# A change to a kernel

A Trainium2 kernel in Tile for eight cores. Each change is traced through the code before it is run; then its result is given, and at the end why.

## The inputs

From the reference program:

~~~python
kernel_name = 'mk_xattn_seq_d1_seqx_r2_d9de99'
~~~

The reference program's inputs, by name, type and shape, before any split over the cores:

~~~text
x: bfloat16 [16, 512, 1024]
ctx_2048: bfloat16 [16, 512, 1024]
L0_xattn_theta_w: bfloat16 [256, 512]
L0_xattn_theta_b: bfloat16 [256]
L0_xattn_phi_w: bfloat16 [256, 512]
L0_xattn_phi_b: bfloat16 [256]
L0_xattn_g_w: bfloat16 [256, 512]
L0_xattn_g_b: bfloat16 [256]
L0_xattn_w_w: bfloat16 [512, 256]
L0_xattn_w_b: bfloat16 [512]
L0_xattn_bn_gamma: bfloat16 [512]
L0_xattn_bn_beta: bfloat16 [512]
L0_xattn_bn_mean: bfloat16 [512]
L0_xattn_bn_var: bfloat16 [512]
~~~

## The kernel

This version passes the check below.

~~~python
from concourse import bass, mybir
from concourse.libnrt import ArmIdentity, get_fabric
from concourse.masks import make_identity
BF = mybir.dt.bfloat16
F32 = mybir.dt.float32
ADD = mybir.AluOpType.add
MULT = mybir.AluOpType.mult
SUB = mybir.AluOpType.subtract
IDENT = mybir.ActivationFunctionType.Identity
N_ARMS = 128
PRE = "L0_xattn_"
def input_shard_spec():
    return {
        "x": (("core_a", "core_b", "hbm"), None, None),
        "ctx_2048": (("core_a", "core_b", "hbm"), None, None),
    }
def kernel(tc, ins, outs):
    nc = tc.nc
    x, ctx = ins["x"], ins["ctx_2048"]
    out = outs[0]
    W = {k: ins[PRE + k] for k in (
        "theta_w", "theta_b", "phi_w", "phi_b", "g_w", "g_b", "w_w", "w_b",
        "bn_gamma", "bn_beta", "bn_mean", "bn_var")}
    NB, C, N = x.shape
    CI = W["theta_w"].shape[0]
    KT = C // 128
    CT = CI // 128
    NT = N // 128
    NCH = 2
    OPC = KT // NCH
    arms = [ArmIdentity(k, n=N_ARMS) for k in range(N_ARMS)]
    pa_of = {a.logical: a.pa for a in arms}
    fabric = get_fabric()
    pid = nc.sync.partition_id()
    is0 = pid == 0
    from contextlib import ExitStack
    with ExitStack() as es:
        const = es.enter_context(tc.tile_pool(name="const", bufs=1))
        io = es.enter_context(tc.tile_pool(name="io", bufs=1))
        work = es.enter_context(tc.tile_pool(name="work", bufs=1))
        rpool = es.enter_context(tc.tile_pool(name="rpool", bufs=1))
        pgps = es.enter_context(tc.tile_pool(name="pgps", bufs=2, space=bass.MemoryType.PSUM))
        mps = es.enter_context(tc.tile_pool(name="mps", bufs=2, space=bass.MemoryType.PSUM))
        ops = es.enter_context(tc.tile_pool(name="ops", bufs=4, space=bass.MemoryType.PSUM))
        recv = {}
        for r in range(1, 8):
            for c in range(NB * NCH):
                recv[r, c] = rpool.tile([128, OPC, N], BF, name=f"recv_{r}_{c}")
        wnat = {}
        for k in ("phi_w", "g_w"):
            wnat[k] = const.tile([128, CT, C], BF, name=f"nat_{k}")
            nc.sync.dma_start(wnat[k][:], W[k].rearrange("(t p) c -> p t c", p=128))
        ctx_sb, x_sb = [], []
        for b in range(NB):
            ctx_sb.append([io.tile([128, KT, N // 2], BF, name=f"ctx_{b}_{h}") for h in range(2)])
            x_sb.append(io.tile([128, KT, N], BF, name=f"x_{b}"))
        def load_ctx(b):
            for h in range(2):
                nc.sync.dma_start(ctx_sb[b][h][:], ctx[b].rearrange("(k p) n -> p k n", p=128)[:, :, h * 512:(h + 1) * 512])
        def load_x(b):
            nc.sync.dma_start(x_sb[b][:], x[b].rearrange("(k p) n -> p k n", p=128))
        load_ctx(0)
        wnat["theta_w"] = const.tile([128, CT, C], BF, name="nat_theta_w")
        nc.sync.dma_start(wnat["theta_w"][:], W["theta_w"].rearrange("(t p) c -> p t c", p=128))
        wnat["w_w"] = const.tile([128, KT, CI], BF, name="nat_w_w")
        nc.sync.dma_start(wnat["w_w"][:], W["w_w"].rearrange("(t p) c -> p t c", p=128))
        load_x(0)
        load_ctx(1)
        load_x(1)
        vecs = ["theta_b", "w_b", "bn_gamma", "bn_beta", "bn_mean", "bn_var"]
        nrow = CT + 5 * KT
        small = const.tile([128, 128], BF, name="small")
        col = {}
        r0 = 0
        nc.gpsimd.memset(small[:], 0.0)
        for k in vecs:
            n = W[k].shape[0] // 128
            nc.scalar.dma_start(small[r0:r0 + n, :], W[k].rearrange("(t p) -> t p", p=128))
            col[k] = (r0, n)
            r0 += n
        biasrow = const.tile([128, 2 * CI], BF, name="biasrow")
        nc.scalar.dma_start(biasrow[:, 0:CI], W["phi_b"][:].partition_broadcast(128))
        nc.scalar.dma_start(biasrow[:, CI:2 * CI], W["g_b"][:].partition_broadcast(128))
        ident = const.tile([128, 128], BF, name="ident")
        make_identity(nc, ident[:])
        smt = const.tile([128, nrow], F32, name="smt")
        pt = ops.tile([128, 128], BF, name="pt_small", tag="ops")
        nc.tensor.transpose(pt[:], small[:], ident[:])
        nc.vector.tensor_copy(smt[:], pt[:, 0:nrow])
        def cols(k):
            a, n = col[k]
            return smt[:, a:a + n]
        s_sc = const.tile([128, KT], F32, name="s_sc")
        cst = const.tile([128, KT], F32, name="cst")
        s_n = const.tile([128, KT], F32, name="s_n")
        nc.vector.tensor_scalar(s_sc[:], cols("bn_var"), 1e-5, None, ADD)
        nc.scalar.activation(s_sc[:], s_sc[:], mybir.ActivationFunctionType.Sqrt)
        nc.vector.reciprocal(s_sc[:], s_sc[:])
        nc.vector.tensor_tensor(s_sc[:], s_sc[:], cols("bn_gamma"), MULT)
        nc.vector.tensor_tensor(cst[:], cols("w_b"), cols("bn_mean"), SUB)
        nc.vector.tensor_tensor(cst[:], cst[:], s_sc[:], MULT)
        nc.vector.tensor_tensor(cst[:], cst[:], cols("bn_beta"), ADD)
        nc.vector.tensor_scalar(s_n[:], s_sc[:], 1.0 / N, None, MULT)
        pgT = const.tile([128, KT, 2 * CI], BF, name="pgT")
        thT = const.tile([128, KT, CI], BF, name="thT")
        wwT = const.tile([128, CT, C], BF, name="wwT")
        wws = const.tile([128, KT, CI], BF, name="wws")
        def transpose_w(name, dst, off):
            for k in range(KT):
                p = ops.tile([128, CI], BF, name="ptw", tag="ops")
                for t in range(CT):
                    nc.tensor.transpose(p[:, t * 128:(t + 1) * 128], wnat[name][:, t, k * 128:(k + 1) * 128], ident[:])
                if k % 2:
                    nc.vector.tensor_copy(dst[:, k, off:off + CI], p[:])
                else:
                    nc.scalar.copy(dst[:, k, off:off + CI], p[:])
        transpose_w("phi_w", pgT, 0)
        transpose_w("g_w", pgT, CI)
        def late_weights():
            transpose_w("theta_w", thT, 0)
            for t in range(KT):
                nc.vector.tensor_scalar(wws[:, t, :], wnat["w_w"][:, t, :], s_n[:, t:t + 1], None, MULT)
            for k in range(CT):
                p = ops.tile([128, C], BF, name="ptww", tag="ops")
                for t in range(KT):
                    nc.tensor.transpose(p[:, t * 128:(t + 1) * 128], wws[:, t, k * 128:(k + 1) * 128], ident[:])
                nc.vector.tensor_copy(wwT[:, k, :], p[:])
        ob = {}
        with tc.collective(
            replica_groups=[list(range(8))],
            shared_outs=[t[:] for t in recv.values()],
            sems=7 * NB * NCH,
        ) as cc:
            sem = {rc: cc.sems[i] for i, rc in enumerate(recv)}
            def send(c):
                for arm in tc.SwitchCoreId([mybir.EngineType.Pool], n=N_ARMS):
                    r = arm.logical % 8
                    dst = pa_of[arm.logical - r]
                    if r == 0:
                        if c == 0:
                            cc.wait_entry_barrier(synchronizes=[])
                        for q in range(1, 8):
                            cc.wait_inc(sem[q, c], bin(fabric.get_dma_mask(
                                pa_of[arm.logical + q].rid, int(pa_of[arm.logical + q].se_id),
                                arm.pa.rid, int(arm.pa.se_id))).count("1"), acquire=[recv[q, c][:]])
                    else:
                        mask = fabric.get_dma_mask(arm.pa.rid, int(arm.pa.se_id), dst.rid, int(dst.se_id))
                        cc.remote_dma(recv[r, c][:], ob[c][:], remote_sem=sem[r, c],
                                      pid=dst.pnc, routing_id=dst.rid, dma_engine_mask=mask)
            def store(src, b, j):
                nc.sync.dma_start(
                    out[b, j * OPC * 128:(j + 1) * OPC * 128, :].rearrange("(t p) n -> p t n", p=128),
                    src, cond=is0)
            def batch(b):
                pg = []
                mt = [mps.tile([128, CI], F32, name=f"mt{t}", tag="mps") for t in range(CT)]
                def mt_step(j):
                    for t in range(CT):
                        nc.tensor.matmul(mt[t][:], pg[j][:, CI + t * 128:CI + (t + 1) * 128], pg[j][:, 0:CI],
                                         start=(j == 0), stop=(j == NT - 1))
                for j in range(NT):
                    p = pgps.tile([128, 2 * CI], F32, name="p_pg", tag="pg")
                    src = ctx_sb[b][j // 4]
                    jj = j % 4
                    for k in range(KT):
                        nc.tensor.matmul(p[:], src[:, k, jj * 128:(jj + 1) * 128], pgT[:, k, :],
                                         start=(k == 0), stop=(k == KT - 1))
                    t = work.tile([128, 2 * CI], BF, name=f"pg_{b}_{j}", tag=f"pg_{j}")
                    nc.vector.tensor_tensor(t[:], p[:], biasrow[:], ADD)
                    pg.append(t)
                    if j >= 2:
                        mt_step(j - 2)
                mt_step(NT - 2)
                mt_step(NT - 1)
                if b == 0:
                    late_weights()
                th = work.tile([128, CT, N], BF, name=f"th_{b}")
                for t in range(CT):
                    for h in range(2):
                        p = ops.tile([128, 512], F32, name="p_th", tag="ops")
                        for k in range(KT):
                            nc.tensor.matmul(p[:], thT[:, k, t * 128:(t + 1) * 128], x_sb[b][:, k, h * 512:(h + 1) * 512],
                                             start=(k == 0), stop=(k == KT - 1))
                        a, _ = col["theta_b"]
                        nc.scalar.activation(th[:, t, h * 512:(h + 1) * 512], p[:], IDENT, bias=smt[:, a + t:a + t + 1])
                mts = work.tile([128, CT, CI], BF, name=f"mts_{b}")
                for t in range(CT):
                    nc.scalar.copy(mts[:, t, :], mt[t][:])
                bt = work.tile([128, CT, C], BF, name=f"bt_{b}")
                for t in range(CT):
                    p = mps.tile([128, C], F32, name="p_bt", tag="mps")
                    for k in range(CT):
                        nc.tensor.matmul(p[:], mts[:, k, t * 128:(t + 1) * 128], wwT[:, k, :],
                                         start=(k == 0), stop=(k == CT - 1))
                    nc.scalar.copy(bt[:, t, :], p[:])
                for j in range(NCH):
                    c = b * NCH + j
                    o = work.tile([128, OPC, N], BF, name=f"ob_{c}")
                    ob[c] = o
                    for i in range(OPC):
                        ot = j * OPC + i
                        for h in range(2):
                            p = ops.tile([128, 512], F32, name="p_o", tag="ops")
                            for k in range(CT):
                                nc.tensor.matmul(p[:], bt[:, k, ot * 128:(ot + 1) * 128], th[:, k, h * 512:(h + 1) * 512],
                                                 start=(k == 0), stop=(k == CT - 1))
                            nc.vector.scalar_tensor_tensor(
                                o[:, i, h * 512:(h + 1) * 512], p[:], cst[:, ot:ot + 1],
                                x_sb[b][:, ot, h * 512:(h + 1) * 512], ADD, ADD)
                    send(c)
                    store(o[:], b, j)
            batch(0)
            for c in range(NCH):
                for r in range(1, 8):
                    store(recv[r, c][:], r * NB, c)
            batch(1)
            for c in range(NCH):
                for r in range(1, 8):
                    store(recv[r, NCH + c][:], r * NB + 1, c)
~~~

## The check

Each version is built for the chip and then run in the instruction-level simulator with its race detector on. The run must end, and the outputs must be finite and agree with the reference within bounds. A version can fail by a data race, a semaphore race, a deadlock, NaN or inf, wrong values, a read of memory that it has not written, or a refusal by the build. The simulator fills memory that was never written with NaN and refuses most reads of bytes that still belong to an earlier tile. Tile gives a tile its slot at its first write; tiles of one tag take their slots in the order in which the code first writes them, while other ready work may be reordered; a deadlock over slots is found when the kernel is built.

## Change 1, to the kernel above

~~~diff
--- before.py
+++ after.py
@@ -1,3 +1,4 @@
+from contextlib import ExitStack
 from concourse import bass, mybir
 from concourse.libnrt import ArmIdentity, get_fabric
 from concourse.masks import make_identity
@@ -7,13 +8,20 @@
 MULT = mybir.AluOpType.mult
 SUB = mybir.AluOpType.subtract
 IDENT = mybir.ActivationFunctionType.Identity
+SQRT = mybir.ActivationFunctionType.Sqrt
+POOL = mybir.EngineType.Pool
 N_ARMS = 128
 PRE = "L0_xattn_"
+PLAN = [
+    [0, 1, 2, 3],
+    [4, 5, 6, 7],
+    [8, 9, 10, 11],
+    [None, 12, 13, 14],
+    [None, 15, None, None],
+]
+ROUNDS = len(PLAN)
 def input_shard_spec():
-    return {
-        "x": (("core_a", "core_b", "hbm"), None, None),
-        "ctx_2048": (("core_a", "core_b", "hbm"), None, None),
-    }
+    return {}
 def kernel(tc, ins, outs):
     nc = tc.nc
     x, ctx = ins["x"], ins["ctx_2048"]
@@ -21,86 +29,96 @@
     W = {k: ins[PRE + k] for k in (
         "theta_w", "theta_b", "phi_w", "phi_b", "g_w", "g_b", "w_w", "w_b",
         "bn_gamma", "bn_beta", "bn_mean", "bn_var")}
-    NB, C, N = x.shape
+    B, C, N = x.shape
     CI = W["theta_w"].shape[0]
     KT = C // 128
     CT = CI // 128
-    NT = N // 128
-    NCH = 2
-    OPC = KT // NCH
+    H = N // 2
+    NT = H // 128
     arms = [ArmIdentity(k, n=N_ARMS) for k in range(N_ARMS)]
     pa_of = {a.logical: a.pa for a in arms}
     fabric = get_fabric()
+    def mask_to(src, dst):
+        return fabric.get_dma_mask(src.rid, int(src.se_id), dst.rid, int(dst.se_id))
     pid = nc.sync.partition_id()
-    is0 = pid == 0
-    from contextlib import ExitStack
+    is0 = nc.sync.snap(pid == 0)
+    pair = nc.sync.snap(pid >> 1)
+    half = nc.sync.snap((pid & 1) * H)
+    def chunks(r):
+        return [[0], [1], [2], [3]] if r == 0 else [[0, 1], [2, 3]]
     with ExitStack() as es:
         const = es.enter_context(tc.tile_pool(name="const", bufs=1))
         io = es.enter_context(tc.tile_pool(name="io", bufs=1))
-        work = es.enter_context(tc.tile_pool(name="work", bufs=1))
+        work = es.enter_context(tc.tile_pool(name="work", bufs=2))
         rpool = es.enter_context(tc.tile_pool(name="rpool", bufs=1))
-        pgps = es.enter_context(tc.tile_pool(name="pgps", bufs=2, space=bass.MemoryType.PSUM))
+        pgps = es.enter_context(tc.tile_pool(name="pgps", bufs=3, space=bass.MemoryType.PSUM))
         mps = es.enter_context(tc.tile_pool(name="mps", bufs=2, space=bass.MemoryType.PSUM))
-        ops = es.enter_context(tc.tile_pool(name="ops", bufs=4, space=bass.MemoryType.PSUM))
-        recv = {}
-        for r in range(1, 8):
-            for c in range(NB * NCH):
-                recv[r, c] = rpool.tile([128, OPC, N], BF, name=f"recv_{r}_{c}")
+        ops = es.enter_context(tc.tile_pool(name="ops", bufs=3, space=bass.MemoryType.PSUM))
+        res = [rpool.tile([128, KT, N], BF, name=f"res_{b}") for b in range(B)]
+        mrecv = [rpool.tile([128, CT, CI], BF, name=f"mrecv_{r}") for r in range(ROUNDS)]
+        warm = const.tile([128, 512], BF, name="warm")
+        nc.vector.memset(warm[:], 0.0)
+        wp = ops.tile([128, 512], F32, name="wp", tag="ops")
+        for i in range(10):
+            nc.tensor.matmul(wp[:], warm[:, 0:128], warm[:], start=True, stop=True)
         wnat = {}
-        for k in ("phi_w", "g_w"):
-            wnat[k] = const.tile([128, CT, C], BF, name=f"nat_{k}")
+        def load_w(k, t):
+            wnat[k] = const.tile([128, t, W[k].shape[1]], BF, name=f"nat_{k}")
             nc.sync.dma_start(wnat[k][:], W[k].rearrange("(t p) c -> p t c", p=128))
-        ctx_sb, x_sb = [], []
-        for b in range(NB):
-            ctx_sb.append([io.tile([128, KT, N // 2], BF, name=f"ctx_{b}_{h}") for h in range(2)])
-            x_sb.append(io.tile([128, KT, N], BF, name=f"x_{b}"))
-        def load_ctx(b):
-            for h in range(2):
-                nc.sync.dma_start(ctx_sb[b][h][:], ctx[b].rearrange("(k p) n -> p k n", p=128)[:, :, h * 512:(h + 1) * 512])
-        def load_x(b):
-            nc.sync.dma_start(x_sb[b][:], x[b].rearrange("(k p) n -> p k n", p=128))
+        ctx_sb, x_sb = {}, {}
+        def batch_of(r):
+            row = PLAN[r]
+            first = next(p for p, b in enumerate(row) if b is not None)
+            have = [p for p, b in enumerate(row) if b is not None]
+            assert all(row[p] == row[first] + p - first for p in have)
+            if len(have) == 4:
+                return pair + row[0], None
+            cond = (pair >= have[0]) if have[-1] == 3 else (pair == have[0])
+            return (pair + (row[first] - first)) % B, cond
+        def load_ctx(r):
+            ctx_sb[r] = io.tile([128, KT, H], BF, name=f"ctx_{r}", tag="ctx", bufs=3)
+            b, cond = batch_of(r)
+            src = ctx[bass.ds(b, 1), :, bass.ds(half, H)].rearrange("b (k p) n -> p (b k) n", p=128)
+            kw = {} if cond is None else dict(cond=cond)
+            if r == 0:
+                for k in range(0, KT, 2):
+                    nc.sync.dma_start(ctx_sb[r][:, k:k + 2, :], src[:, k:k + 2, :], **kw)
+            else:
+                nc.sync.dma_start(ctx_sb[r][:], src, **kw)
+        def load_x(r):
+            x_sb[r] = io.tile([128, KT, H], BF, name=f"x_{r}", tag="x", bufs=3)
+            b, cond = batch_of(r)
+            kw = {} if cond is None else dict(cond=cond)
+            nc.sync.dma_start(x_sb[r][:], x[bass.ds(b, 1), :, bass.ds(half, H)].rearrange("b (k p) n -> p (b k) n", p=128), **kw)
+        load_w("phi_w", CT)
+        load_w("g_w", CT)
         load_ctx(0)
-        wnat["theta_w"] = const.tile([128, CT, C], BF, name="nat_theta_w")
-        nc.sync.dma_start(wnat["theta_w"][:], W["theta_w"].rearrange("(t p) c -> p t c", p=128))
-        wnat["w_w"] = const.tile([128, KT, CI], BF, name="nat_w_w")
-        nc.sync.dma_start(wnat["w_w"][:], W["w_w"].rearrange("(t p) c -> p t c", p=128))
+        load_w("theta_w", CT)
         load_x(0)
+        load_w("w_w", KT)
         load_ctx(1)
         load_x(1)
+        load_ctx(2)
+        load_x(2)
         vecs = ["theta_b", "w_b", "bn_gamma", "bn_beta", "bn_mean", "bn_var"]
         nrow = CT + 5 * KT
         small = const.tile([128, 128], BF, name="small")
         col = {}
         r0 = 0
         nc.gpsimd.memset(small[:], 0.0)
+        biasrow = const.tile([128, 2 * CI], BF, name="biasrow")
+        nc.gpsimd.dma_start(biasrow[:, 0:CI], W["phi_b"][:].partition_broadcast(128))
+        nc.gpsimd.dma_start(biasrow[:, CI:2 * CI], W["g_b"][:].partition_broadcast(128))
         for k in vecs:
             n = W[k].shape[0] // 128
-            nc.scalar.dma_start(small[r0:r0 + n, :], W[k].rearrange("(t p) -> t p", p=128))
+            nc.gpsimd.dma_start(small[r0:r0 + n, :], W[k].rearrange("(t p) -> t p", p=128))
             col[k] = (r0, n)
             r0 += n
-        biasrow = const.tile([128, 2 * CI], BF, name="biasrow")
-        nc.scalar.dma_start(biasrow[:, 0:CI], W["phi_b"][:].partition_broadcast(128))
-        nc.scalar.dma_start(biasrow[:, CI:2 * CI], W["g_b"][:].partition_broadcast(128))
         ident = const.tile([128, 128], BF, name="ident")
         make_identity(nc, ident[:])
-        smt = const.tile([128, nrow], F32, name="smt")
-        pt = ops.tile([128, 128], BF, name="pt_small", tag="ops")
-        nc.tensor.transpose(pt[:], small[:], ident[:])
-        nc.vector.tensor_copy(smt[:], pt[:, 0:nrow])
-        def cols(k):
-            a, n = col[k]
-            return smt[:, a:a + n]
-        s_sc = const.tile([128, KT], F32, name="s_sc")
-        cst = const.tile([128, KT], F32, name="cst")
-        s_n = const.tile([128, KT], F32, name="s_n")
-        nc.vector.tensor_scalar(s_sc[:], cols("bn_var"), 1e-5, None, ADD)
-        nc.scalar.activation(s_sc[:], s_sc[:], mybir.ActivationFunctionType.Sqrt)
-        nc.vector.reciprocal(s_sc[:], s_sc[:])
-        nc.vector.tensor_tensor(s_sc[:], s_sc[:], cols("bn_gamma"), MULT)
-        nc.vector.tensor_tensor(cst[:], cols("w_b"), cols("bn_mean"), SUB)
-        nc.vector.tensor_tensor(cst[:], cst[:], s_sc[:], MULT)
-        nc.vector.tensor_tensor(cst[:], cst[:], cols("bn_beta"), ADD)
-        nc.vector.tensor_scalar(s_n[:], s_sc[:], 1.0 / N, None, MULT)
+        for r in range(ROUNDS):
+            if None in PLAN[r]:
+                nc.gpsimd.memset(mrecv[r][:], 0.0)
         pgT = const.tile([128, KT, 2 * CI], BF, name="pgT")
         thT = const.tile([128, KT, CI], BF, name="thT")
         wwT = const.tile([128, CT, C], BF, name="wwT")
@@ -116,8 +134,26 @@
                     nc.scalar.copy(dst[:, k, off:off + CI], p[:])
         transpose_w("phi_w", pgT, 0)
         transpose_w("g_w", pgT, CI)
+        smt = const.tile([128, nrow], F32, name="smt")
+        s_sc = const.tile([128, KT], F32, name="s_sc")
+        cst = const.tile([128, KT], F32, name="cst")
+        s_n = const.tile([128, KT], F32, name="s_n")
+        def cols(k):
+            a, n = col[k]
+            return smt[:, a:a + n]
         def late_weights():
+            pt = ops.tile([128, 128], BF, name="pt_small", tag="ops")
+            nc.tensor.transpose(pt[:], small[:], ident[:])
+            nc.vector.tensor_copy(smt[:], pt[:, 0:nrow])
             transpose_w("theta_w", thT, 0)
+            nc.vector.tensor_scalar(s_sc[:], cols("bn_var"), 1e-5, None, ADD)
+            nc.scalar.activation(s_sc[:], s_sc[:], SQRT)
+            nc.vector.reciprocal(s_sc[:], s_sc[:])
+            nc.vector.tensor_tensor(s_sc[:], s_sc[:], cols("bn_gamma"), MULT)
+            nc.vector.tensor_tensor(cst[:], cols("w_b"), cols("bn_mean"), SUB)
+            nc.vector.tensor_tensor(cst[:], cst[:], s_sc[:], MULT)
+            nc.vector.tensor_tensor(cst[:], cst[:], cols("bn_beta"), ADD)
+            nc.vector.tensor_scalar(s_n[:], s_sc[:], 1.0 / N, None, MULT)
             for t in range(KT):
                 nc.vector.tensor_scalar(wws[:, t, :], wnat["w_w"][:, t, :], s_n[:, t:t + 1], None, MULT)
             for k in range(CT):
@@ -125,95 +161,109 @@
                 for t in range(KT):
                     nc.tensor.transpose(p[:, t * 128:(t + 1) * 128], wws[:, t, k * 128:(k + 1) * 128], ident[:])
                 nc.vector.tensor_copy(wwT[:, k, :], p[:])
-        ob = {}
+        n_sems = ROUNDS + sum(len(chunks(r)) * sum(b is not None for b in PLAN[r]) for r in range(ROUNDS))
         with tc.collective(
             replica_groups=[list(range(8))],
-            shared_outs=[t[:] for t in recv.values()],
-            sems=7 * NB * NCH,
+            shared_outs=[t[:] for t in res + mrecv],
+            sems=n_sems,
         ) as cc:
-            sem = {rc: cc.sems[i] for i, rc in enumerate(recv)}
-            def send(c):
-                for arm in tc.SwitchCoreId([mybir.EngineType.Pool], n=N_ARMS):
-                    r = arm.logical % 8
-                    dst = pa_of[arm.logical - r]
-                    if r == 0:
-                        if c == 0:
-                            cc.wait_entry_barrier(synchronizes=[])
-                        for q in range(1, 8):
-                            cc.wait_inc(sem[q, c], bin(fabric.get_dma_mask(
-                                pa_of[arm.logical + q].rid, int(pa_of[arm.logical + q].se_id),
-                                arm.pa.rid, int(arm.pa.se_id))).count("1"), acquire=[recv[q, c][:]])
-                    else:
-                        mask = fabric.get_dma_mask(arm.pa.rid, int(arm.pa.se_id), dst.rid, int(dst.se_id))
-                        cc.remote_dma(recv[r, c][:], ob[c][:], remote_sem=sem[r, c],
-                                      pid=dst.pnc, routing_id=dst.rid, dma_engine_mask=mask)
-            def store(src, b, j):
-                nc.sync.dma_start(
-                    out[b, j * OPC * 128:(j + 1) * OPC * 128, :].rearrange("(t p) n -> p t n", p=128),
-                    src, cond=is0)
-            def batch(b):
+            free = list(cc.sems)
+            msem = [free.pop() for _ in range(ROUNDS)]
+            osem = {(r, p, c): free.pop() for r in range(ROUNDS) for p in range(4) if PLAN[r][p] is not None
+                    for c in range(len(chunks(r)))}
+            def exchange(r, src):
+                for arm in tc.SwitchCoreId([POOL], n=N_ARMS):
+                    k = arm.logical % 8
+                    if PLAN[r][k // 2] is None:
+                        continue
+                    dst = pa_of[arm.logical ^ 1]
+                    cc.remote_dma(mrecv[r][:], src[:], remote_sem=msem[r],
+                                  pid=dst.pnc, routing_id=dst.rid, dma_engine_mask=mask_to(arm.pa, dst))
+                    cc.wait_inc(msem[r], mask_to(dst, arm.pa).bit_count(), acquire=[mrecv[r][:]])
+            def send(r, c, ts, ob):
+                for arm in tc.SwitchCoreId([POOL], n=N_ARMS):
+                    k = arm.logical % 8
+                    root = arm.logical - k
+                    if k == 0:
+                        for p in range(4):
+                            b = PLAN[r][p]
+                            if b is None:
+                                continue
+                            who = [2 * p + h for h in range(2) if 2 * p + h]
+                            total = sum(mask_to(pa_of[root + q], arm.pa).bit_count() for q in who)
+                            acq = [res[b][:, ts[0]:ts[-1] + 1, :]] if p else [res[b][:, t, H:N] for t in ts]
+                            cc.wait_inc(osem[r, p, c], total, acquire=acq)
+                    elif PLAN[r][k // 2] is not None:
+                        b = PLAN[r][k // 2]
+                        h = k % 2
+                        dst = pa_of[root]
+                        cc.remote_dma_fused([bass.RemoteDMATransfer(
+                            dma_engine_mask=mask_to(arm.pa, dst),
+                            pieces=[([ob[:, t, 0:H]],
+                                     [bass.Dst(res[b][:, t, h * H:(h + 1) * H], rid=dst.rid, pnc=dst.pnc,
+                                               write_sem=osem[r, k // 2, c].sem)]) for t in ts])])
+            def stores(r):
+                for ts in chunks(r):
+                    for b in PLAN[r]:
+                        if b is not None:
+                            nc.sync.dma_start(
+                                out[b, ts[0] * 128:(ts[-1] + 1) * 128, :].rearrange("(t p) n -> p t n", p=128),
+                                res[b][:, ts[0]:ts[-1] + 1, :], cond=is0)
+            def round_(r):
                 pg = []
-                mt = [mps.tile([128, CI], F32, name=f"mt{t}", tag="mps") for t in range(CT)]
+                mt = mps.tile([128, CT, CI], F32, name="mt", tag="mps")
                 def mt_step(j):
                     for t in range(CT):
-                        nc.tensor.matmul(mt[t][:], pg[j][:, CI + t * 128:CI + (t + 1) * 128], pg[j][:, 0:CI],
-                                         start=(j == 0), stop=(j == NT - 1))
+                        nc.tensor.matmul(mt[:, t, :], pg[j][:, CI + t * 128:CI + (t + 1) * 128], pg[j][:, 0:CI],
+                                         start=(j == 0 and t == 0), stop=(j == NT - 1), skip_group_check=True)
                 for j in range(NT):
                     p = pgps.tile([128, 2 * CI], F32, name="p_pg", tag="pg")
-                    src = ctx_sb[b][j // 4]
-                    jj = j % 4
                     for k in range(KT):
-                        nc.tensor.matmul(p[:], src[:, k, jj * 128:(jj + 1) * 128], pgT[:, k, :],
+                        nc.tensor.matmul(p[:], ctx_sb[r][:, k, j * 128:(j + 1) * 128], pgT[:, k, :],
                                          start=(k == 0), stop=(k == KT - 1))
-                    t = work.tile([128, 2 * CI], BF, name=f"pg_{b}_{j}", tag=f"pg_{j}")
+                    t = work.tile([128, 2 * CI], BF, name=f"pg_{j}", tag=f"pg_{j}")
                     nc.vector.tensor_tensor(t[:], p[:], biasrow[:], ADD)
                     pg.append(t)
-                    if j >= 2:
-                        mt_step(j - 2)
-                mt_step(NT - 2)
+                    if j:
+                        mt_step(j - 1)
                 mt_step(NT - 1)
-                if b == 0:
+                mpart = work.tile([128, CT, CI], BF, name="mpart")
+                nc.scalar.copy(mpart[:], mt[:])
+                exchange(r, mpart)
+                if r == 0:
                     late_weights()
-                th = work.tile([128, CT, N], BF, name=f"th_{b}")
+                th = work.tile([128, CT, H], BF, name="th")
+                a, _ = col["theta_b"]
                 for t in range(CT):
-                    for h in range(2):
-                        p = ops.tile([128, 512], F32, name="p_th", tag="ops")
-                        for k in range(KT):
-                            nc.tensor.matmul(p[:], thT[:, k, t * 128:(t + 1) * 128], x_sb[b][:, k, h * 512:(h + 1) * 512],
-                                             start=(k == 0), stop=(k == KT - 1))
-                        a, _ = col["theta_b"]
-                        nc.scalar.activation(th[:, t, h * 512:(h + 1) * 512], p[:], IDENT, bias=smt[:, a + t:a + t + 1])
-                mts = work.tile([128, CT, CI], BF, name=f"mts_{b}")
-                for t in range(CT):
-                    nc.scalar.copy(mts[:, t, :], mt[t][:])
-                bt = work.tile([128, CT, C], BF, name=f"bt_{b}")
+                    p = ops.tile([128, H], F32, name="p_th", tag="ops")
+                    for k in range(KT):
+                        nc.tensor.matmul(p[:], thT[:, k, t * 128:(t + 1) * 128], x_sb[r][:, k, :],
+                                         start=(k == 0), stop=(k == KT - 1))
+                    nc.scalar.activation(th[:, t, :], p[:], IDENT, bias=smt[:, a + t:a + t + 1])
+                mts = work.tile([128, CT, CI], BF, name="mts")
+                nc.vector.tensor_tensor(mts[:], mt[:], mrecv[r][:], ADD)
+                bt = work.tile([128, CT, C], BF, name="bt")
                 for t in range(CT):
                     p = mps.tile([128, C], F32, name="p_bt", tag="mps")
                     for k in range(CT):
                         nc.tensor.matmul(p[:], mts[:, k, t * 128:(t + 1) * 128], wwT[:, k, :],
                                          start=(k == 0), stop=(k == CT - 1))
                     nc.scalar.copy(bt[:, t, :], p[:])
-                for j in range(NCH):
-                    c = b * NCH + j
-                    o = work.tile([128, OPC, N], BF, name=f"ob_{c}")
-                    ob[c] = o
-                    for i in range(OPC):
-                        ot = j * OPC + i
-                        for h in range(2):
-                            p = ops.tile([128, 512], F32, name="p_o", tag="ops")
-                            for k in range(CT):
-                                nc.tensor.matmul(p[:], bt[:, k, ot * 128:(ot + 1) * 128], th[:, k, h * 512:(h + 1) * 512],
-                                                 start=(k == 0), stop=(k == CT - 1))
-                            nc.vector.scalar_tensor_tensor(
-                                o[:, i, h * 512:(h + 1) * 512], p[:], cst[:, ot:ot + 1],
-                                x_sb[b][:, ot, h * 512:(h + 1) * 512], ADD, ADD)
-                    send(c)
-                    store(o[:], b, j)
-            batch(0)
-            for c in range(NCH):
-                for r in range(1, 8):
-                    store(recv[r, c][:], r * NB, c)
-            batch(1)
-            for c in range(NCH):
-                for r in range(1, 8):
-                    store(recv[r, NCH + c][:], r * NB + 1, c)
+                if PLAN[r][0] is not None:
+                    ob = res[PLAN[r][0]]
+                else:
+                    ob = io.tile([128, KT, H], BF, name=f"ob_{r}", tag="ob")
+                for c, ts in enumerate(chunks(r)):
+                    for t in ts:
+                        p = ops.tile([128, H], F32, name="p_o", tag="ops")
+                        for k in range(CT):
+                            nc.tensor.matmul(p[:], bt[:, k, t * 128:(t + 1) * 128], th[:, k, :],
+                                             start=(k == 0), stop=(k == CT - 1))
+                        nc.vector.scalar_tensor_tensor(ob[:, t, 0:H], p[:], cst[:, t:t + 1], x_sb[r][:, t, :], ADD, ADD)
+                    send(r, c, ts, ob)
+            for r in range(ROUNDS):
+                round_(r)
+                if r + 3 < ROUNDS:
+                    load_ctx(r + 3)
+                    load_x(r + 3)
+                stores(r)
~~~

### Trace

1. Hunks in order.
 - Header: `PLAN` (5 rounds by 4 pairs), `input_shard_spec` returns `{}`, so `x` and `ctx` are whole, B = 16.
 - Registers `is0`, `pair`, `half` are snapped on sync.
 - Pools: work bufs 2; PSUM pools 3 + 2 + 3.
 - `recv` becomes `res[0..15]` and `mrecv[0..4]`; warm-up matmuls into an `ops` bank.
 - `load_ctx`/`load_x`: tags `ctx` and `x`, bufs 3, conditional for rounds 3 and 4.
 - Small loads move to gpsimd; `mrecv[3]` and `mrecv[4]` get a memset; the BN constants move into `late_weights`.
 - Collective: `msem`, `osem`, `exchange`, `send` with a fused remote DMA; `stores`.
 - `mt` becomes one tile; `mts` adds `mrecv`; `ob` is a `res` tile or an `io` tile.

2. Shapes and space. `p_bt` of [128, C] F32 and `p_pg` of [128, 2*CI] F32 each fit one bank; the old ctx loads use N/2 = 512. With C = 512, CI = 256: KT = 4, CT = 2, H = 512, NT = 4. In bytes per partition: res 16 × 8192 = 131072; mrecv 5120; const 1024 + 8192 + 256 + 1024 + 256 + 4096 + 3 × 2048 + 96 + 3 × 32 = 21184; io 12288 + 12288 + 4096 = 28672; work 2 × (4096 + 1024 + 2048 + 1024 + 2048) = 20480. Sum 206528, or about 202 KiB, below about 208. PSUM has 3 + 2 + 3 = 8 banks. It fits.

3. Do the `mt` halves clear one another? `mt` is 2 × 256 × 4 = 2048 bytes, one bank. Only `start=(j == 0 and t == 0)` sets the first flag. The Trainium skill's PSUM page says that this clears the bits of the whole bank in the written quadrants, and that a later matmul without the flag overwrites where the bit is clear. So j=0, t=1 overwrites columns 256..511, and j=1..3 add in both halves. The flag placement is right.

4. Slots of `mps`: round 0 writes mt (slot 0), bt0 (slot 1), bt1 (slot 0, after mt). Its reads `nc.scalar.copy(mpart[:], mt[:])` and the `mts` add both precede bt0's matmuls through `mts`, so mt can release. Round 1's mt takes the next one after bt0's copy. No cycle over slots. The ACT and DVE reads of mt's bank are kept apart by Tile's same-bank tracking between two engines.

5. Can the exchange hang? Each arm issues `cc.remote_dma` and then `cc.wait_inc`, and both cores of a pair have the same entry in `PLAN`. Core 0 waits in `send(0, ...)` for cores 1 to 7; they wait there for nothing, and core 1's next exchange needs core 0 only after core 0's wait has been met. Round 3's None arms skip both send and wait. No cycle. The explicit `wait_entry_barrier` is gone; core 0 now issues a remote DMA itself in round 0, as the senders of the old code did without that call. How the builder places the barrier is not printed.

6. Semaphore count: 5 + 16 + 8 + 8 + 6 + 2 = 45, and the pops are 5 and 40. In `send`, rounds 1 and later put two pieces in one transfer, each naming the same `write_sem`, while `total` counts one mask per sender. If every piece raised the semaphore, the wait would be met early. Whether a fused transfer raises once per engine or once per piece is not printed, so this stays open and does not carry the verdict.

7. Which halves land where? Core 1 sends to `res[0][:, t, 512:1024]`; core 0 writes `ob[:, t, 0:H]` of the same tile locally. These bytes are disjoint. For p = 0 `who` is [1] and the acquire covers H:N; for p ≥ 1 it covers the whole rows. `stores(r)` reads afterwards, under `cond=is0`. Non-root cores use their own `res[0]`, `res[4]`, `res[8]` as staging, into which no peer writes.

8. Batch numbers. Round 0: pair + 0. Round 3: first = 1, pair + 11, so pairs 1, 2, 3 give 12, 13, 14, with `cond = (pair >= 1)`. Round 4: pair + 14, so pair 1 gives 15, with `cond = (pair == 1)`; pair 3 gives 17 % 16 = 1, in range. The slice `b (k p) n -> p (b k) n` merges, since b has size 1.

9. What do the skipped pairs read? On cores 0 and 1 in round 3, `load_ctx(3)` writes `ctx_sb[3]` only by `nc.sync.dma_start(ctx_sb[r][:], src, **kw)` with a false cond. The tag has `bufs=3`, so ctx_3 takes the slot of ctx_0. No memset precedes it: the loop with `if None in PLAN[r]` fills only `mrecv[r]`. Then `round_(3)` runs on every core without a guard, and its first matmul is `nc.tensor.matmul(p[:], ctx_sb[r][:, k, j * 128:(j + 1) * 128], pgT[:, k, :], ...)`. On core 0 the bytes there were last written for ctx_0.

10. Does something close this? The values are finite, and the garbage results are never sent: `exchange` skips cores 0 and 1 by `continue`, in `send` core 0 only waits and `elif PLAN[r][k // 2] is not None` skips core 1, and `stores` skips None. So no output would be wrong. But the check refuses most reads of bytes that still belong to an earlier tile, whatever the use of the result. The dependence tracking sees the conditional DMA as the write, so the build itself does not complain.

11. Other moved reads. `smt` is written in `late_weights` during round 0, before `th` uses its bias; `wws` reads `s_n` after it is computed. `mrecv[3]` on cores 0 and 1 holds zeros from the memset. `ob` of rounds 3 and 4 is fully written for t = 0..3 before any read. The `mts` add has one PSUM input and one SBUF input, which is legal on VectorE. gpsimd DMAs touch SBUF and DRAM only.

12. Weighing. Slots, banks, halves and waits of rounds 0 to 2 hold on the printed lines, apart from the fused increment count, which is open. Certain on every schedule is that idle pairs in round 3 read `ctx_sb[3]` after a skipped load, over ctx_0's bytes. The forecast is a refused stale read there; what remains in doubt is whether a skipped conditional DMA still hands its bytes to the new tile.

Verdict before the run: it reads memory that it has not written, or goes out of bounds (chance of passing: 40 in 100).

### Result

The version read memory that it had not written, or went out of bounds.

~~~text
concourse.bass_interp.WorkerFailure: Worker process crashed during simulation: 1 (exit code 1), 2 (exit code 1), 7 (exit code 1), 8 (exit code 1)
Worker 1 raised RuntimeError: Attempt to read data for sbuf tensor ctx_3_1320 (id: 57) accessed memory that's potentially conflicting with
- ctx_0_155 (line 79, id: 30)
(The other workers' errors are in this exception's `raised`, and on stderr.)
~~~

## Trying a fix

Steps 9 and 10 found this fault: the message's `ctx_3_1320` (id 57) overlaps `ctx_0_155` (id 30), line 79, on Worker 1. Idle pairs need every `ctx` and `x` tile of rounds 3 and 4 written; memsets supply that and keep the conditional loads.

~~~diff
--- before.py
+++ after.py
@@ -78,4 +78,6 @@
         def load_ctx(r):
             ctx_sb[r] = io.tile([128, KT, H], BF, name=f"ctx_{r}", tag="ctx", bufs=3)
+            if None in PLAN[r]:
+                nc.gpsimd.memset(ctx_sb[r][:], 0.0)
             b, cond = batch_of(r)
             src = ctx[bass.ds(b, 1), :, bass.ds(half, H)].rearrange("b (k p) n -> p (b k) n", p=128)
@@ -88,4 +90,6 @@
         def load_x(r):
             x_sb[r] = io.tile([128, KT, H], BF, name=f"x_{r}", tag="x", bufs=3)
+            if None in PLAN[r]:
+                nc.gpsimd.memset(x_sb[r][:], 0.0)
             b, cond = batch_of(r)
             kw = {} if cond is None else dict(cond=cond)
~~~

Each memset runs on all cores before the conditional load, so the new tile owns its bytes even where the load is skipped; Tile orders the load after it. Space is unchanged, and the memset waits only for readers of the tile three rounds earlier, so no slot cycle arises. The main risk is a hidden fault in the fused sends: two pieces share one `write_sem` while `total` counts one mask per sender. Chance of passing: 66 in 100.

The patched version passed the check.

The run confirms that the memsets of the `ctx` and `x` tiles of rounds 3 and 4 cure the refused read; it was not run on a chip. Neither hunk was tested alone. The conditional loads stay, but on cores that do load, the load is now also ordered after a memset that they do not need. Idle cores still compute these rounds, now on zeros, and still discard the results, so the memsets satisfy the check's rule and change no output. Passing settles the forecast's doubt about `write_sem` for this check alone.

## Why change 1 failed

The deciding rule is the check's own: most reads of bytes that still belong to an earlier tile are refused, and the run shows that a skipped write does not hand them over. Before the change each `ctx` and `x` tile had its own name in a pool of `bufs=1`, and its load carried no `cond`.

On a chip the code shows no harm from this read: the bytes are finite input data, `exchange` skips idle arms by `continue`, `send` requires `PLAN[r][k // 2] is not None`, and `stores` skips None. Only the checker objects.

The trace in hindsight. Steps 9 and 10 decided it. The doubt left in step 12, whether a skipped load hands its bytes to the new tile, is settled: it does not.

Step 5 is false in its wait model: "Core 0 waits in `send(0, ...)`". By default `cc.wait_inc` executes nothing and holds no engine; later accesses to the acquired `res` and `mrecv` ranges wait for the counts. Its finding of no cycle still stands: the patched version runs the same `exchange` and `send` and passes.

Step 6 left the fused increment count open because the builder's rule is not printed; the patch does not touch those lines and the patched version passes.

Step 11 is false in one harmless detail: `ob` of rounds 3 and 4 is not fully written before any read, because `send` for chunk 0 follows the writes of t = 0 and 1 only. Each send still reads only the parts already written.

To carry over. When a load into a rotating tagged tile becomes conditional, check whether any core that skips it still reads the tile: the simulator refuses most such reads unless something else, such as an unconditional memset before the load, has written the new tile.
